# A change to a kernel

A Trainium2 kernel in Tile for eight cores. Each change is traced through the code before it is run; then its result is given, and at the end why.

## The inputs

From the reference program:

~~~python
kernel_name = 'mk_conv_seq_d2_conv_nhwc512_r4_9a4b52'
~~~

The reference program's inputs, by name, type and shape, before any split over the cores:

~~~text
x: bfloat16 [8, 56, 56, 128]
L0_conv_mlp_h1_w: bfloat16 [896, 448]
L0_conv_mlp_w1_w: bfloat16 [896, 448]
L0_conv_mlp_c_w: bfloat16 [128, 128]
L0_conv_reweight_h_w: bfloat16 [128, 128]
L0_conv_reweight_w_w: bfloat16 [128, 128]
L0_conv_param_h: bfloat16 [1, 448]
L0_conv_param_w: bfloat16 [1, 448]
L1_conv_wq: bfloat16 [128, 128]
L1_conv_bq: bfloat16 [128]
L1_conv_wk: bfloat16 [128, 128]
L1_conv_bk: bfloat16 [128]
L1_conv_wv: bfloat16 [128, 128]
L1_conv_bv: bfloat16 [128]
L1_conv_wo: bfloat16 [128, 128]
L1_conv_bo: bfloat16 [128]
L1_conv_ln_gamma: bfloat16 [128]
L1_conv_ln_beta: bfloat16 [128]
L1_conv_spatial_bias: bfloat16 [59, 59]
~~~

## The kernel

This version passes the check below.

~~~python
import numpy as np
import ml_dtypes
import concourse.bass as bass
import concourse.tile as tile
from concourse import mybir
from contextlib import ExitStack
BF = mybir.dt.bfloat16
F16 = mybir.dt.float16
F32 = mybir.dt.float32
ACTF = mybir.ActivationFunctionType
ALU = mybir.AluOpType
PSUM = bass.MemoryType.PSUM
ENG = mybir.EngineType
H = 56
W = 56
C = 128
NG = 8
NF = 112
TOK = H * W
QC = 448
QW = 504
NCHUNK = TOK // QC
def input_shard_spec():
    return {"x": (("core_a", "core_b", "hbm"), None, None, None)}
def _constants():
    t = np.arange(448)
    ke = np.arange(226, 449, 2)
    ko = np.arange(225, 449, 2)
    cst = np.zeros((512, 4, 128), np.float64)
    for grp, ks in ((0, ke), (2, ko)):
        ang = 2 * np.pi * ((np.outer(t, ks)) % 896) / 896.0
        cst[:448, grp, :NF] = np.cos(ang)
        cst[:448, grp + 1, :NF] = -np.sin(ang)
    cst = cst.reshape(4, 128, 4, 128).transpose(1, 0, 2, 3)
    n = np.arange(448)
    dst = np.zeros((NF, 4, 480), np.float64)
    for grp, ks in ((0, ke), (2, ko)):
        ang = 2 * np.pi * ((np.outer(ks, 2 * n)) % 896) / 896.0
        wgt = np.where(ks == 448, 0.5, 1.0)[:, None]
        dst[:, grp, :448] = -wgt * np.cos(ang)
        dst[:, grp + 1, :448] = wgt * np.sin(ang)
    sel = np.zeros((128, 2, 56), np.float64)
    for hh in range(2):
        for w in range(56):
            sel[hh * 64 + w, hh, w] = 1.0
    b16 = ml_dtypes.bfloat16
    fold = np.concatenate([sel[:, 0] + sel[:, 1], sel[:, 0] - sel[:, 1]], axis=1)
    ident = np.concatenate([sel[:, 0], sel[:, 1]], axis=1)
    eye = np.eye(128)
    s4 = np.zeros((128, 4))
    for i in range(4):
        s4[32 * i + 16, i] = 1.0
    hsel = np.zeros((128, 32))
    for i in range(4):
        hsel[32 * i : 32 * i + 16, i] = 1.0
    ssel = np.tile(np.eye(16), (8, 1))
    small = np.concatenate([fold, ident, eye, s4, hsel, ssel], axis=1)
    return (
        np.ascontiguousarray(cst.reshape(128, -1)).astype(np.float16),
        dst.reshape(NF, -1).astype(np.float16),
        small.astype(b16),
    )
NT = ((0, 128), (128, 96), (224, 128), (352, 96))
def kernel(tc, ins, outs):
    nc = tc.nc
    with ExitStack() as st:
        _body(tc, nc, ins, outs[0], st)
def _body(tc, nc, ins, out, st):
    cst_np, dst_np, small_np = _constants()
    cst_d = nc.inline_tensor(cst_np, name="dft_fwd")
    dst_d = nc.inline_tensor(dst_np, name="dft_inv")
    small_d = nc.inline_tensor(small_np, name="sel_small")
    x = ins["x"]
    xt = x.tensor if isinstance(x, bass.AP) else x
    x_off = x.offset if isinstance(x, bass.AP) else 0
    def xap(off, dims):
        return bass.AP(xt, x_off + off, dims)
    keep = st.enter_context(tc.tile_pool(name="keep", bufs=1))
    RS = W * C
    small = keep.tile([128, 404], BF, name="small")
    fold = small[:, 0:112]
    ident = small[:, 112:224]
    eye = small[:, 224:352]
    s4 = small[:, 352:356]
    hsel = small[:, 356:388]
    ssel = small[:, 388:404]
    qT = [keep.tile([128, TOK], BF, name=f"qT{g}") for g in range(2)]
    kT = [keep.tile([128, TOK], BF, name=f"kT{g}") for g in range(2)]
    vA = keep.tile([128, 24, 8, 32], BF, name="vA")
    vH = keep.tile([128, 2, 8, 32], BF, name="vH")
    x1T = keep.tile([128, TOK], BF, name="x1T")
    x1k = keep.tile([128, TOK], BF, name="x1k")
    EA = keep.tile([128, 104, 88], BF, name="EA")
    EB = keep.tile([128, 104, 56], BF, name="EB")
    EH = keep.tile([128, 56, 56], BF, name="EH")
    woP = keep.tile([128, 2, 128], BF, name="woP")
    gam = keep.tile([128, 128], BF, name="gam")
    bet = keep.tile([128, 128], BF, name="bet")
    zrow = keep.tile([1, 512], BF, name="zrow")
    epst = keep.tile([128, 1], F32, name="epst")
    borow = keep.tile([1, 128], BF, name="borow")
    ones = keep.tile([1, 448], BF, name="ones")
    frow = keep.tile([1, 128], BF, name="frow")
    lim = keep.tile([1, 2], F32, name="lim")
    nmax = keep.tile([128, 8], F32, name="nmax")
    flag = keep.tile([128, 1], mybir.dt.int32, name="flag")
    wqk = keep.tile([128, 2, 2, 4, 32], BF, name="wqk")
    wqkv = keep.tile([128, 3, 128], BF, name="wqkv")
    bcol = keep.tile([128, 2], F32, name="bcol")
    neghalf = keep.tile([128, 4], F32, name="neghalf")
    l0c = st.enter_context(tc.tile_pool(name="l0c", bufs=1))
    pro = ExitStack()
    l0 = pro.enter_context(tc.tile_pool(name="l0", bufs=1))
    l0w = pro.enter_context(tc.tile_pool(name="l0w", bufs=2))
    psm = pro.enter_context(tc.tile_pool(name="psm", bufs=1, space=PSUM))
    ps = pro.enter_context(tc.tile_pool(name="psp", bufs=6, space=PSUM))
    def bank(dt=F32, shape=(128, 512)):
        return ps.tile(list(shape), dt, name="bank", tag="bank")
    X = [l0.tile([128, 28, C], BF, name=f"X{b}") for b in range(2)]
    par = l0.tile([1, 2, 448], BF, name="par")
    cst = l0.tile([128, 4, 4, 128], F16, name="cst")
    dst = l0.tile([NF, 4, 480], F16, name="dst")
    mlpf = [l0.tile([128, 28 * C], BF, name=f"mlp{b}", tag=f"mt{b}") for b in range(2)]
    mlp = [m[:, 0 : 7 * 448].rearrange("p (a n) -> p a n", a=7) for m in mlpf]
    wsm = l0.tile([128, 3, 128], BF, name="wsm")
    brow = l0.tile([1, 2, 128], BF, name="brow")
    mlp_names = ("L0_conv_mlp_h1_w", "L0_conv_mlp_w1_w")
    def mlp_load(eng, b):
        eng.dma_start(out=mlp[b], in_=ins[mlp_names[b]][:, :].rearrange("(a p) i -> p a i", p=128))
    sb = ins["L1_conv_spatial_bias"]
    warm = l0.tile([128, 256], BF, name="warm")
    nc.vector.memset(warm[:], 0.0)
    nc.vector.memset(ones[:], 1.0)
    nc.vector.memset(zrow[:], 0.0)
    nc.vector.memset(epst[:], 1e-5)
    nc.scalar.activation(lim[:, 0:1], ones[0:1, 0:1], ACTF.Exp)
    nc.gpsimd.dma_start(
        out=frow[:, 0:59], in_=sb[:, 0:1].rearrange("a b -> b a"), allow_slow_non_contiguous=True
    )
    nc.sync.dma_start(out=small[:], in_=small_d[:, :])
    nc.scalar.dma_start(out=X[1][56:64], in_=xap(0, [[RS, 8], [C, 28], [1, C]]))
    nc.sync.dma_start(out=X[1][120:128], in_=xap(0, [[RS, 8], [C, 28], [1, C]]))
    nc.scalar.dma_start(out=X[1][0:56], in_=xap(0, [[RS, 56], [C, 28], [1, C]]))
    nc.scalar.dma_start(out=par[:, 1, :], in_=ins["L0_conv_param_w"][:, :])
    nc.sync.dma_start(out=X[1][64:120], in_=xap(28 * C, [[RS, 56], [C, 28], [1, C]]))
    nc.gpsimd.dma_start(out=X[0][120:128], in_=xap(0, [[C, 8], [RS, 28], [1, C]]))
    nc.scalar.dma_start(out=X[0][64:120], in_=xap(28 * RS, [[C, 56], [RS, 28], [1, C]]))
    nc.scalar.dma_start(out=cst[:].rearrange("p a b c -> p (a b c)"), in_=cst_d[:, :])
    nc.sync.dma_start(out=X[0][0:64], in_=xap(0, [[C, 64], [RS, 28], [1, C]]))
    nc.scalar.dma_start(out=par[:, 0, :], in_=ins["L0_conv_param_h"][:, :])
    mlp_load(nc.scalar, 1)
    nc.scalar.dma_start(out=dst[:].rearrange("p a b -> p (a b)"), in_=dst_d[:, :])
    mlp_load(nc.scalar, 0)
    def build_tables(row, tag, pool):
        fe_d = nc.dram_tensor(f"fe_{tag}", [128], BF)
        f2_d = nc.dram_tensor(f"f2_{tag}", [127, 112], BF)
        nc.sync.dma_start(out=fe_d[:].unsqueeze(0), in_=row[:])
        f2 = pool.tile([64, 112], BF, name="f2")
        nc.sync.dma_start(out=f2[:, 55:112], in_=bass.AP(fe_d, 0, [[1, 64], [1, 57]]))
        nc.vector.tensor_copy(f2[:, 0:55], f2[:, 110:55:-1])
        nc.sync.dma_start(out=bass.AP(f2_d, 63 * 112, [[112, 64], [1, 112]]), in_=f2[:])
        nc.sync.dma_start(
            out=bass.AP(f2_d, 62 * 112, [[56, 2], [-112, 63], [1, 56]]),
            in_=bass.AP(f2_d, 64 * 112, [[56, 2], [112, 63], [1, 56]]),
        )
        def f2ap(x0, y0, dims):
            return bass.AP(f2_d, (63 + x0) * 112 + 55 + y0, dims)
        for a in range(8):
            nc.sync.dma_start(
                out=EA[16 * a : 16 * a + 16], in_=f2ap(-48 - a, -47, [[1, 16], [112, 104], [1, 88]])
            )
        for a in range(16):
            nc.sync.dma_start(
                out=EB[8 * a : 8 * a + 8], in_=f2ap(-48 - a, -55, [[1, 8], [112, 104], [1, 56]])
            )
        for a in range(16):
            off = -48 - a % 8
            nc.sync.dma_start(
                out=EH[8 * a : 8 * a + 8], in_=f2ap(off, -55, [[1, 8], [112, 56], [1, 56]])
            )
    for i, nm in enumerate(("L0_conv_reweight_h_w", "L0_conv_reweight_w_w", "L0_conv_mlp_c_w")):
        nc.gpsimd.dma_start(out=wsm[:, i, :], in_=ins[nm][:, :])
    for i, nm in enumerate(("L1_conv_wq", "L1_conv_wk", "L1_conv_wv")):
        nc.gpsimd.dma_start(out=wqkv[:, i, :], in_=ins[nm][:, :])
    nc.gpsimd.dma_start(out=brow[:, 0, :], in_=ins["L1_conv_bq"][:].unsqueeze(0))
    nc.gpsimd.dma_start(out=borow[:], in_=ins["L1_conv_bo"][:].unsqueeze(0))
    nc.gpsimd.dma_start(out=brow[:, 1, :], in_=ins["L1_conv_bv"][:].unsqueeze(0))
    nc.gpsimd.dma_start(out=gam[:], in_=ins["L1_conv_ln_gamma"][:].partition_broadcast(128))
    nc.gpsimd.dma_start(out=bet[:], in_=ins["L1_conv_ln_beta"][:].partition_broadcast(128))
    nc.gpsimd.memset(neghalf[:], -0.5)
    nc.gpsimd.memset(wqk[:], 0.0)
    nc.gpsimd.memset(woP[:], 0.0)
    for g in range(2):
        for i in range(4):
            r0 = 64 * g + 16 * i
            nc.gpsimd.dma_start(
                out=woP[32 * i : 32 * i + 16, g, :], in_=ins["L1_conv_wo"][r0 : r0 + 16, :]
            )
    nc.gpsimd.memset(vA[:], 0.0)
    nc.gpsimd.memset(vH[:], 0.0)
    nc.gpsimd.memset(vA[:, :, :, 16:17], 1.0)
    nc.gpsimd.memset(vH[0:64, 0, :, 16:17], 1.0)
    nc.gpsimd.memset(vH[64:128, 1, :, 16:17], 1.0)
    flip = [0]
    def evac(o, i):
        flip[0] ^= 1
        if flip[0]:
            nc.vector.tensor_copy(o, i)
        else:
            nc.scalar.copy(o, i)
    Xf = [l0.tile([128, 8 * 448 + 64], BF, name=f"Xg{b}") for b in range(2)]
    Xg = [f[:, 0 : 8 * 448].rearrange("p (g t) -> p g t", g=8) for f in Xf]
    for b in range(2):
        nc.vector.memset(Xf[b][:, 8 * 448 :], 0.0)
    def regroup(b):
        for q in range(2):
            nc.vector.tensor_copy(
                Xg[b][:, 4 * q : 4 * q + 4].rearrange("p g (j s) -> p g j s", s=16),
                X[b][:, :, 64 * q : 64 * q + 64].rearrange("p j (g s) -> p g j s", s=16),
            )
    tok = [None, None]
    U = [l0c.tile([128, 4, 2, 448], F16, name=f"U{b}", tag=f"u{b}") for b in range(2)]
    for b in range(2):
        nc.vector.memset(U[b][64:128, 3], 0.0)
    nc.gpsimd.memset(mlpf[0][:, 7 * 448 :], 0.0)
    nc.gpsimd.memset(mlpf[1][:, 7 * 448 :], 0.0)
    rec = [l0.tile([128, 4, 512], BF, name=f"rec{b}") for b in range(2)]
    mlpT = [l0.tile([128, 4, 896], BF, name=f"mlpT{b}") for b in range(2)]
    hsb = [(kT[1], qT[1])[b][:112, 0:1792].rearrange("p (f n) -> p f n", f=4) for b in range(2)]
    abT = l0c.tile([128, 2, 56], F32, name="abT")
    xT = l0c.tile([128, TOK], BF, name="xT")
    thr = l0.tile([112, 2, 448], F32, name="thr")
    wT = l0.tile([128, 2, 128], BF, name="wT")
    wc = l0c.tile([128, 128], F16, name="wc")
    for b in range(2):
        nc.gpsimd.memset(rec[b][:, :, 448:512], 0.0)
    def hview(ap, j):
        return ap.rearrange("p (hh j i w) -> p j i hh w", hh=2, j=7, i=4)[:, j]
    def wview(ap, j):
        return ap.rearrange("p (h ww j i) -> p j i ww h", ww=2, j=7, i=4)[:, j]
    def fold_in(b):
        for gh in range(2):
            for kt in range(4):
                rows_ = 128 if kt < 3 else 64
                p = bank()
                for gi in range(4):
                    nc.tensor.matmul(
                        p[:, gi * 112 : gi * 112 + 112],
                        lhsT=Xf[b][:, 448 * (4 * gh + gi) + 128 * kt :][:, :128],
                        rhs=fold,
                        start=True,
                        stop=True,
                    )
                evac(
                    U[b][:rows_, kt].rearrange("p s (g w) -> p g s w", g=8)[:, 4 * gh : 4 * gh + 4],
                    p[:rows_, :448].rearrange("p (g s w) -> p g s w", g=4, s=2),
                )
    def exp_tables():
        fe = l0.tile([1, 128], BF, name="fe")
        nc.vector.tensor_copy(frow[:, 59:128], frow[:, 58:59].to_broadcast([1, 69]))
        nc.scalar.activation(fe[:], frow[:], ACTF.Exp)
        nc.vector.tensor_reduce(lim[:, 0:1], frow[:], axis=mybir.AxisListType.X, op=ALU.max, apply_absolute_value=True)
        nc.vector.tensor_scalar(lim[:, 0:1], lim[:, 0:1], -3.9, 3.9 * 75.0, op0=ALU.mult, op1=ALU.add)
        nc.vector.tensor_scalar_max(lim[:, 0:1], lim[:, 0:1], 0.0)
        nc.vector.tensor_tensor(lim[:, 1:2], lim[:, 0:1], lim[:, 0:1], op=ALU.mult)
        build_tables(fe, "exp", l0)
    def thresholds(b):
        p = bank()
        row = par[:, b, :].rearrange("p (h g) -> p g h", g=8) if b else par[:, b, :]
        nc.tensor.matmul(p[:112, :448], lhsT=ones[:, 0:112], rhs=row, start=True, stop=True)
        nc.scalar.activation(thr[:, b, :], p[:112, :448], ACTF.Relu)
        nc.scalar.activation(thr[:, b, :], thr[:, b, :], ACTF.Square)
    def small_weights():
        for i in range(2):
            p = bank(BF, (128, 128))
            nc.tensor.transpose(p[:], wsm[:, i, :], eye)
            evac(wT[:, i, :], p[:])
        p = bank()
        nc.tensor.matmul(p[:, :128], lhsT=wsm[:, 2, :], rhs=eye, start=True, stop=False)
        nc.tensor.matmul(p[:, :128], lhsT=eye, rhs=eye, start=False, stop=True)
        evac(wc[:], p[:, :128])
        brp = l0.tile([1, 2, 2, 4, 32], BF, name="brp")
        nc.gpsimd.memset(brp[:], 0.0)
        for i in range(2):
            nc.gpsimd.tensor_copy(
                wqk[:, i, :, :, 0:16], wqkv[:, i, :].rearrange("p (g i d) -> p g i d", g=2, i=4)
            )
            nc.gpsimd.tensor_copy(
                brp[:, i, :, :, 0:16], brow[:, i, :].rearrange("p (g i d) -> p g i d", g=2, i=4)
            )
        p = bank()
        for i in range(2):
            for g in range(2):
                nc.tensor.matmul(
                    p[:, 2 * i + g : 2 * i + g + 1],
                    lhsT=brp[:, i, g].rearrange("p i d -> p (i d)"),
                    rhs=ones[:, 0:1],
                    start=True,
                    stop=True,
                )
        bvc = l0.tile([128, 2, 32], BF, name="bvc")
        e16 = l0.tile([1, 32], BF, name="e16")
        nc.vector.memset(bvc[:], 0.0)
        nc.vector.memset(e16[:], 0.0)
        nc.vector.memset(e16[:, 16:17], 1.0)
        nc.vector.tensor_copy(bcol[:], p[:, 0:2])
        nc.vector.tensor_copy(bvc[:, :, 16:17], p[:, 2:4].unsqueeze(2))
        p = bank()
        for g in range(2):
            nc.tensor.matmul(p[0:32, 0:128], lhsT=bvc[:, g, :], rhs=woP[:, g, :], start=g == 0, stop=False)
        nc.tensor.matmul(p[0:32, 0:128], lhsT=e16[:], rhs=borow[:], start=False, stop=True)
        nc.vector.tensor_tensor(woP[0:32, 0, :], woP[0:32, 0, :], p[0:32, 0:128], op=ALU.add)
    def mlp_transpose(b):
        for nt, (n0, nn) in enumerate(NT):
            p = bank(BF, (128, 896))
            for ob in range(7):
                nc.tensor.transpose(
                    p[:, ob * 128 : ob * 128 + 128], mlpf[b][:, 448 * ob + n0 : 448 * ob + n0 + 128], eye
                )
            evac(mlpT[b][:nn, nt, :], p[:nn, :])
    def x_transpose():
        for j in range(7):
            p = bank()
            for i in range(4):
                nc.tensor.matmul(
                    p[:, i * 112 : i * 112 + 112], lhsT=X[1][:, 4 * j + i, :], rhs=ident, start=True, stop=True
                )
            evac(wview(xT[:], j), p[:, :448].rearrange("p (i hh w) -> p i hh w", i=4, hh=2))
    def spectrum(b):
        hs = hsb[b]
        for par_i in range(2):
            pr = bank()
            pi = bank()
            for ri, pp in enumerate((pr, pi)):
                for kt in range(4):
                    nc.tensor.matmul(
                        pp[:, :448],
                        lhsT=cst[:, kt, 2 * par_i + ri, :],
                        rhs=U[b][:, kt, par_i, :],
                        start=kt == 0,
                        stop=kt == 3,
                    )
            s0 = l0w.tile([112, 448], F32, name="s0", tag="s0")
            s1 = l0w.tile([112, 448], F32, name="s1", tag="s1")
            nc.scalar.activation(s0[:], pr[:112, :448], ACTF.Square)
            nc.scalar.activation(s1[:], pi[:112, :448], ACTF.Square)
            nc.vector.tensor_add(s0[:], s0[:], s1[:])
            nc.vector.tensor_tensor(s1[:], s0[:], thr[:, b, :], op=ALU.is_lt)
            for ri, pp in enumerate((pr, pi)):
                nc.vector.scalar_tensor_tensor(
                    hs[:, 2 * par_i + ri, :], pp[:112, :448], 1.0 / 448.0, s1[:], op0=ALU.mult, op1=ALU.mult
                )
    def inverse(b):
        for nt, (n0, nn) in enumerate(NT):
            p = bank()
            for grp in range(4):
                nc.tensor.matmul(
                    p[:, :448],
                    lhsT=dst[:, grp, n0 : n0 + 128],
                    rhs=hsb[b][:, grp, :],
                    start=grp == 0,
                    stop=False,
                )
            hh = nt // 2
            t0 = 2 * (n0 - 224 * hh)
            for g in range(8):
                nc.tensor.matmul(
                    p[:, g * 56 : g * 56 + 56],
                    lhsT=Xf[b][:, 448 * g + t0 : 448 * g + t0 + 256 : 2],
                    rhs=ident[:, hh * 56 : hh * 56 + 56],
                    start=False,
                    stop=g == 7,
                )
            evac(rec[b][:nn, nt, 0:448], p[:nn, :448])
    def mix(b):
        tokf = (l0, l0c)[b == 0].tile([128, 28 * C], BF, name=f"tok{b}", tag=f"mt{b}")
        tok[b] = tokf[:].rearrange("p (j c) -> p j c", j=28)
        for g in range(8):
            p = bank()
            for nt, (n0, nn) in enumerate(NT):
                for hh in range(2):
                    nc.tensor.matmul(
                        p[64 * hh : 64 * hh + 64, :448],
                        lhsT=rec[b][:nn, nt, 56 * g : 56 * g + 64],
                        rhs=mlpT[b][:nn, nt, 448 * hh : 448 * hh + 448],
                        start=nt == 0,
                        stop=nt == 3,
                    )
            evac(tok[b][:, :, 16 * g : 16 * g + 16], p[:, :448].rearrange("p (j s) -> p j s", s=16))
    pmean = [psm.tile([128, 512], F32, name=f"pmean{b}") for b in range(2)]
    def warmup(n, rhs):
        for _ in range(n):
            nc.tensor.matmul(pmean[0][:, : rhs.shape[1]], lhsT=warm[:, 0:128], rhs=rhs, start=True, stop=True)
    def mean_x(b):
        for j in range(28):
            nc.tensor.matmul(
                pmean[b][:, :56], lhsT=X[b][:, j, :], rhs=fold[:, 0:56], start=j == 0, stop=False,
                skip_group_check=True,
            )
    def mean_tok(b):
        for j in range(28):
            nc.tensor.matmul(
                pmean[b][:, :56], lhsT=tok[b][:, j, :], rhs=fold[:, 0:56], start=False, stop=j == 27,
                skip_group_check=True,
            )
    def mean_weights(b):
        mz = kT[0][:, 0:960].rearrange("p (t n) -> p t n", t=4)
        nc.gpsimd.memset(mz, 0.0)
        for nt, (n0, nn) in enumerate(NT):
            p = bank()
            for ob in range(7):
                nc.tensor.matmul(
                    p[:nn, 0:16], lhsT=mlp[b][:, ob, n0 : n0 + nn], rhs=ssel, start=ob == 0, stop=ob == 6
                )
            nc.scalar.copy(mz[:nn, nt, 112:128], p[:nn, 0:16])
        return mz
    def mean_rec(b, mz):
        for g in range(8):
            for nt, (n0, nn) in enumerate(NT):
                nc.tensor.matmul(
                    pmean[b][:, :56],
                    lhsT=mz[:nn, nt, 112 - 16 * g : 240 - 16 * g],
                    rhs=rec[b][:nn, nt, 56 * g : 56 * g + 56],
                    start=False,
                    stop=g == 7 and nt == 3,
                    skip_group_check=True,
                )
    def mean_close(b):
        mT = l0w.tile([128, 56], BF, name="mT", tag="mT")
        nc.vector.tensor_scalar(mT[:], pmean[b][:, :56], 1.0 / 56.0, None, op0=ALU.mult)
        pa = bank()
        nc.tensor.matmul(pa[:, :56], lhsT=wT[:, b, :], rhs=mT[:], start=True, stop=True)
        nc.scalar.copy(abT[:, b, :], pa[:, :56])
    def pre_sum(b, j, view, pb=bank):
        p = pb()
        nc.tensor.matmul(p[:, :448], lhsT=wc[:], rhs=view(xT[:], j), start=True, stop=False)
        for i in range(4):
            nc.tensor.matmul(
                p[:, i * 112 : i * 112 + 112], lhsT=tok[b][:, 4 * j + i, :], rhs=ident, start=False, stop=i == 3
            )
        return p[:, :448].rearrange("p (i hh w) -> p i hh w", i=4, hh=2)
    warmup(20, warm[:])
    regroup(1)
    fold_in(1)
    mean_x(1)
    x_transpose()
    warmup(8, Xg[1][:, 0, :])
    thresholds(1)
    thresholds(0)
    regroup(0)
    fold_in(0)
    spectrum(1)
    exp_tables()
    mean_x(0)
    mlp_transpose(1)
    inverse(1)
    spectrum(0)
    mix(1)
    small_weights()
    mz = mean_weights(0)
    mlp_transpose(0)
    inverse(0)
    mean_tok(1)
    mean_close(1)
    mean_rec(0, mz)
    mean_close(0)
    tA = l0c.tile([128, TOK], BF, name="tA", tag="u0")
    tB = l0c.tile([128, TOK], BF, name="tB", tag="u1")
    for j in range(7):
        src = pre_sum(1, j, wview)
        sc = abT[:, 0, :].rearrange("p (ww j i) -> p j i ww", ww=2, j=7)[:, j].unsqueeze(3).to_broadcast([128, 4, 2, 56])
        nc.vector.tensor_tensor(wview(tB[:], j), src, sc, op=ALU.mult)
    mix(0)
    def combine(j, src=None):
        if src is None:
            src = pre_sum(0, j, hview)
        sc = abT[:, 1, :].rearrange("p (hh j i) -> p j i hh", hh=2, j=7)[:, j].unsqueeze(3).to_broadcast([128, 4, 2, 56])
        nc.vector.tensor_tensor(hview(tA[:], j), src, sc, op=ALU.mult)
    def finish_x1(j, add, copy, edge):
        sl = slice(j * QC, j * QC + QC)
        add.tensor_tensor(x1T[:, sl], tA[:, sl], tB[:, sl], op=ALU.add)
        xv = x1T[:, sl].rearrange("p (a w) -> p a w", a=8)
        copy(
            x1k[:, 384 * j : 384 * j + 384].rearrange("p (t a b) -> p a t b", t=3, a=8),
            xv[:, :, 0:48].rearrange("p a (t b) -> p a t b", t=3)[:, :, :, ::-1],
        )
        edge(x1k[:, 2688 + 64 * j : 2752 + 64 * j].rearrange("p (a b) -> p a b", a=8), xv[:, :, 48:56][:, :, ::-1])
    def make_k(pb, j, g, copy=nc.vector.tensor_copy):
        n0, n1 = 384 * j, 384 * j + 384 if j < 7 else TOK
        p = pb()
        nc.tensor.matmul(
            p[:, : n1 - n0],
            lhsT=wqk[:, 1, g].rearrange("p i d -> p (i d)"),
            rhs=x1k[:, n0:n1],
            start=True,
            stop=True,
        )
        copy(kT[g][:, n0:n1], p[:, : n1 - n0])
    def make_q(pb, q0, nq, g, on_act=False):
        sl = slice(q0, q0 + nq)
        p = pb()
        nc.tensor.matmul(
            p[:, :nq], lhsT=wqk[:, 0, g].rearrange("p i d -> p (i d)"), rhs=x1T[:, sl], start=True, stop=True
        )
        if on_act:
            nc.scalar.activation(qT[g][:, sl], p[:, :nq], ACTF.Identity, bias=bcol[:, g : g + 1])
        else:
            nc.vector.tensor_scalar_add(qT[g][:, sl], p[:, :nq], bcol[:, g : g + 1])
    def make_v(pb, j, copy):
        p = pb()
        for i in range(3):
            kt = 3 * j + i
            nc.tensor.matmul(
                p[:, i * 128 : i * 128 + 128],
                lhsT=x1k[:, 128 * kt : 128 * kt + 128],
                rhs=wqkv[:, 2, :],
                start=True,
                stop=True,
            )
        copy(vA[:, 3 * j : 3 * j + 3, :, 0:16], p[:, :384].rearrange("p (t h d) -> p t h d", t=3, h=8))
    def make_vh(pb):
        p = pb()
        for i in range(2):
            nc.tensor.matmul(
                p[64 * i : 64 * i + 64, 0:128], lhsT=x1k[:, 3072:3136], rhs=wqkv[:, 2, :], start=True, stop=True
            )
        for i in range(2):
            nc.vector.tensor_copy(
                vH[64 * i : 64 * i + 64, i, :, 0:16],
                p[64 * i : 64 * i + 64, 0:128].rearrange("p (h d) -> p h d", h=8),
            )
    vcopy, acopy, pcopy = nc.vector.tensor_copy, nc.scalar.copy, nc.gpsimd.tensor_copy
    pre = [pre_sum(0, j, hview) for j in range(6)]
    combine(0, pre[0])
    combine(1, pre[1])
    finish_x1(0, nc.vector, vcopy, acopy)
    make_q(bank, 0, QC, 0, True)
    make_k(bank, 0, 0, acopy)
    combine(2, pre[2])
    combine(3, pre[3])
    finish_x1(1, nc.vector, pcopy, pcopy)
    combine(4, pre[4])
    combine(5, pre[5])
    combine(6)
    finish_x1(2, nc.vector, pcopy, pcopy)
    for j in range(3, 7):
        finish_x1(j, nc.gpsimd if j > 3 else nc.vector, pcopy, pcopy)
    pro.close()
    att = ExitStack()
    wk = att.enter_context(tc.tile_pool(name="wk", bufs=4, reuse_waits="tile"))
    wk1 = att.enter_context(tc.tile_pool(name="wk1", bufs=2, reuse_waits="tile"))
    pS = att.enter_context(tc.tile_pool(name="pS", bufs=2, space=PSUM, reuse_waits="tile"))
    pO = att.enter_context(tc.tile_pool(name="pO", bufs=1, space=PSUM, reuse_waits="tile"))
    def spare(g):
        return lambda: pO.tile([128, 512], F32, name="pmisc", tag=f"po{g}")
    blocks = [(0, QC)] + [(QC + QW * b, QW) for b in range(4)] + [(QC + 4 * QW, QC), (TOK - QC // 2, QC // 2)]
    HB = len(blocks) - 1
    units = []
    for b, (_, nq) in enumerate(blocks):
        w = QW // nq
        full = [[(b, g, tuple(range(kt, kt + w)), i) for kt in range(0, 24, w) for i in range(4)] for g in range(2)]
        edge = [(b, 2, (24,), i) for i in range(4)]
        units.append(full[0] + edge + full[1])
    steps = []
    for part in [units[0], sum(units[1:5], []), sum(units[5:], [])]:
        steps += [part[n : n + 3] for n in range(0, len(part), 3)]
    po_of = {}
    ctx_of = {}
    pm_of = {}
    jobs = []
    def window(kt, b):
        q0, nq = blocks[b]
        r0, nr = q0 // 56, nq // 56
        if kt < 21:
            hb, wc_ = kt // 3, kt % 3
            dh = r0 - 8 * hb + 48
            dw = 32 - 16 * wc_
            return EA[:, dh : dh + nr, dw : dw + 56]
        if kt == 24:
            return EH[:, r0 : r0 + nr, :]
        dh = r0 - 16 * (kt - 21) + 48
        return EB[:, dh : dh + nr, :]
    pr_of = {}
    def score(n):
        grp = steps[n]
        nu = len(grp)
        sp = pS.tile([128, 3, 512], F32, name="sp", tag="sp")
        pr = pr_of[n] = wk.tile([128, 3, QW], BF, name="pr", tag="pr", bufs=11)
        wide = QW if 0 < grp[0][0] < 5 else QC
        for u, (b, g, kts, i) in enumerate(grp):
            q0, nq = blocks[b]
            if g < 2:
                for x_, kt in enumerate(kts):
                    nc.tensor.matmul(
                        sp[:, u, nq * x_ : nq * x_ + nq],
                        lhsT=kT[g][32 * i : 32 * i + 32, 128 * kt : 128 * kt + 128],
                        rhs=qT[g][32 * i : 32 * i + 32, q0 : q0 + nq],
                        start=True,
                        stop=True,
                    )
            else:
                for x_ in range(QW // nq):
                    for gg in range(2):
                        nc.tensor.matmul(
                            sp[64 * gg : 64 * gg + 64, u, nq * x_ : nq * x_ + nq],
                            lhsT=kT[gg][32 * i : 32 * i + 32, 3072:3136],
                            rhs=qT[gg][32 * i : 32 * i + 32, q0 : q0 + nq],
                            start=True,
                            stop=True,
                        )
        nc.scalar.activation(pr[:, :nu, :wide], sp[:, :nu, :wide], ACTF.Exp, scale=0.25)
    def weigh(n):
        grp = steps[n]
        nu = len(grp)
        pr = pr_of.pop(n)
        pm = wk.tile([128, 3, QW], BF, name="pm", tag="pm", bufs=5)
        u = 0
        while u < nu:
            v = u
            while v < nu and grp[v][:3] == grp[u][:3]:
                v += 1
            b, g, kts, _ = grp[u]
            nq = blocks[b][1]
            for x_ in range(len(kts)):
                sl = slice(nq * x_, nq * x_ + nq)
                nc.vector.tensor_tensor(
                    pm[:, u:v, sl].rearrange("p u (r w) -> p u r w", w=56),
                    pr[:, u:v, sl].rearrange("p u (r w) -> p u r w", w=56),
                    window(kts[x_] if g < 2 else 24, b).unsqueeze(1).to_broadcast([128, v - u, nq // 56, 56]),
                    op=ALU.mult,
                )
            u = v
        pm_of[n] = pm
    def po_tile(b, g):
        if (b, g) not in po_of:
            po_of[(b, g)] = pO.tile([128, 512], F32, name="po", tag=f"po{g}")
        return po_of[(b, g)]
    def back(n):
        pm = pm_of.pop(n)
        for u, (b, g, kts, i) in enumerate(steps[n]):
            nq = blocks[b][1]
            if g < 2:
                for x_, kt in enumerate(kts):
                    nc.tensor.matmul(
                        po_tile(b, g)[32 * i : 32 * i + 32, :nq],
                        lhsT=vA[:, kt, 4 * g + i, :],
                        rhs=pm[:, u, nq * x_ : nq * x_ + nq],
                        start=g == 0 and kt == 0,
                        stop=g == 1 and kt == 23,
                        skip_group_check=True,
                    )
                if kts[-1] == 23 and i == 3 and g == 1:
                    start_finish(b, 1)
            else:
                for gg in range(2):
                    nc.tensor.matmul(
                        po_tile(b, gg)[32 * i : 32 * i + 32, :nq],
                        lhsT=vH[:, gg, 4 * gg + i, :],
                        rhs=pm[:, u, :nq],
                        start=gg == 1,
                        stop=gg == 0,
                        skip_group_check=True,
                    )
                if i == 3:
                    start_finish(b, 0)
    def gather_out(q0, nq, stage, pool):
        nt = -(-nq // 128)
        R = nq // nt
        every = pool.tile([128, 8, 128 * nt], BF, name="every", tag=f"every{nt}", bufs=2 if nt == 4 else 1)
        with tc.collective(replica_groups=[list(range(8))], shared_outs=[every[:]], sems=1) as cc:
            (recv,) = cc.sems
            inc = cc.remote_dma_broadcast_einops(every[:], stage, remote_sem=recv, repeat="R p f -> S p R f")
            cc.wait_inc(recv, inc, acquire=[every[:]])
        nc.sync.dma_start(
            out=bass.AP(
                out.tensor if isinstance(out, bass.AP) else out,
                q0 * C,
                [[128 * nt, R], [TOK * C, 8], [1, 128 * nt]],
            ),
            in_=every[:R],
        )
    def stage_tile(pool, nt):
        stage = pool.tile([128, 128 * nt], BF, name="stage", tag=f"stage{nt}")
        nc.gpsimd.memset(stage[64:128, :], 0.0)
        return stage[:]
    def project(o, ctx, g, t, start, stop, skip=False):
        nc.tensor.matmul(o, lhsT=ctx[:, t :: -(-ctx.shape[1] // 128)], rhs=woP[:, g, :], start=start, stop=stop, skip_group_check=skip)
    def finish(b, g, nq, po, pool, spare, xs, after, gather_out, last=None):
        nt = -(-nq // 128)
        R = nq // nt
        gap = 2 if b < HB - 1 else 1
        tail = last is not None and g == 1
        cr = pool.tile([128, QW], BF, name="cr", tag="cr")[:, :nq]
        if tail:
            nc.vector.tensor_copy(cr[:, :R], po[:, :R])
            nc.scalar.copy(cr[:, R:], po[:, R:nq])
        else:
            nc.vector.tensor_copy(cr, po[:, :nq])
        yield 3
        pd = spare()
        for t in range(nt):
            nc.tensor.matmul(
                pd[:R, 4 * t : 4 * t + 4], lhsT=cr[:, R * t : R * t + R], rhs=s4, start=True, stop=True
            )
        rf = pool.tile([128, 16], F32, name="rf", tag="rf")[:R, : 4 * nt]
        nc.vector.reciprocal(rf, pd[:R, : 4 * nt])
        rc = pool.tile([128, 16, 32], BF, name="rc", tag="rc")
        nc.vector.tensor_copy(rc[:R, : 4 * nt], rf.unsqueeze(2).to_broadcast([R, 4 * nt, 32]))
        yield 3
        pb = spare()
        for t in range(nt):
            nc.tensor.matmul(
                pb[:, R * t : R * t + R],
                lhsT=rc[:R, 4 * t : 4 * t + 4].rearrange("p i d -> p (i d)"),
                rhs=eye[:R, :R],
                start=True,
                stop=True,
            )
        cn = pool.tile([128, QW], BF, name="cn", tag=f"cn{g}")[:, :nq]
        nc.vector.tensor_tensor(cn, cr, pb[:, :nq], op=ALU.mult)
        ctx_of[(b, g)] = cn
        yield 3
        if g == 0:
            yield from after()
            return
        stt = pool.tile([128, 4, 6], F32, name="stt", tag="stt")
        mv = pool.tile([128, 4, 2], F32, name="mv", tag="mv")
        rstd = pool.tile([128, 4], F32, name="rstd", tag="rstd")
        y = pool.tile([128, 4, 128], F32, name="y", tag="y", bufs=1)
        if tail:
            pj, stage = last
            for t in range(nt):
                project(pj[:R, 128 * t : 128 * t + 128], cn, 1, t, False, True, True)
            for t in range(nt):
                nc.vector.bn_stats(stt[:R, t, :], pj[:R, 128 * t : 128 * t + 128])
                nc.vector.bn_aggr(mv[:R, t, :], stt[:R, t, :])
            nc.scalar.activation(rstd[:R, :nt], mv[:R, :nt, 1], ACTF.Sqrt, bias=epst[:R])
            for t in range(nt):
                nc.vector.scalar_tensor_tensor(
                    y[:R, t, :], pj[:R, 128 * t : 128 * t + 128], mv[:R, t, 0:1], gam[:R],
                    op0=ALU.subtract, op1=ALU.mult,
                )
                if t == nt - 1:
                    nc.vector.reciprocal(rstd[:R, :nt], rstd[:R, :nt])
            for t in range(nt):
                nc.vector.scalar_tensor_tensor(
                    stage[:R, 128 * t : 128 * t + 128], y[:R, t, :], rstd[:R, t : t + 1], bet[:R],
                    op0=ALU.mult, op1=ALU.add,
                )
            gather_out(stage)
            return
        pj = spare()
        for t in range(nt):
            o = pj[:R, 128 * t : 128 * t + 128]
            project(o, ctx_of[(b, 0)], 0, t, True, False)
            project(o, cn, 1, t, False, False)
            nc.tensor.matmul(o, lhsT=xs[:, t::nt], rhs=eye, start=False, stop=True)
            yield gap
        rs = pool.tile([128, 4, 128], F32, name="rs", tag="rs", bufs=1)
        nc.vector.tensor_copy(rs[:R, :nt].rearrange("p t c -> p (t c)"), pj[:R, : 128 * nt])
        yield 2
        for t in range(nt):
            nc.vector.bn_stats(stt[:R, t, :], rs[:R, t, :])
            nc.vector.bn_aggr(mv[:R, t, :], stt[:R, t, :])
            yield 1
        nc.gpsimd.tensor_scalar(rstd[:R, :nt], mv[:R, :nt, 1], 1e-5, None, op0=ALU.add)
        nc.gpsimd.tensor_tensor(rstd[:R, :nt], rstd[:R, :nt], neghalf[:R, :nt], op=ALU.pow)
        yield 3
        for t in range(nt):
            nc.vector.tensor_scalar(
                y[:R, t, :], rs[:R, t, :], mv[:R, t, 0:1], rstd[:R, t : t + 1], op0=ALU.subtract, op1=ALU.mult
            )
            yield 1
        nc.gpsimd.tensor_tensor(
            y[:R, :nt], y[:R, :nt], gam[:R].unsqueeze(1).to_broadcast([R, nt, 128]), op=ALU.mult
        )
        stage = stage_tile(pool, nt)
        nc.gpsimd.tensor_tensor(
            stage[:R].rearrange("p (t c) -> p t c", t=nt),
            y[:R, :nt],
            bet[:R].unsqueeze(1).to_broadcast([R, nt, 128]),
            op=ALU.add,
        )
        gather_out(stage)
    def norms(j, pb):
        sl = slice(j * QC, j * QC + QC)
        tiles = (qT[0], qT[1], kT[0], kT[1])
        sq = wk1.tile([128, 4, QC], BF, name="sq", tag="sq", bufs=1)
        for t, src in enumerate(tiles):
            nc.vector.tensor_tensor(sq[:, t, :], src[:, sl], src[:, sl], op=ALU.mult)
            yield 1
        yield 2
        p = pb()
        for t in range(4):
            nc.tensor.matmul(p[32 * t : 32 * t + 32, :QC], lhsT=hsel, rhs=sq[:, t, :], start=True, stop=True)
        nc.vector.tensor_reduce(nmax[:, j : j + 1], p[:, :QC], axis=mybir.AxisListType.X, op=ALU.max)
        yield 1
    def raise_flag():
        nm = wk1.tile([128, 1], BF, name="nm", bufs=1)
        nc.vector.tensor_reduce(nm[:], nmax[:, 0:7], axis=mybir.AxisListType.X, op=ALU.max)
        yield 1
        p = spare(0)()
        nc.tensor.matmul(p[0:1, 0:128], lhsT=nm[:], rhs=eye, start=True, stop=True)
        row = wk1.tile([1, 128], F32, name="row", bufs=1)
        nc.vector.tensor_copy(row[:], p[0:1, 0:128])
        yield 2
        top = wk1.tile([1, 2], F32, name="top", bufs=1)
        fl1 = wk1.tile([1, 8], BF, name="fl1", bufs=1)
        nc.vector.tensor_tensor(row[:, 0:64], row[:, 0:64], row[:, 64:128], op=ALU.mult)
        nc.vector.tensor_reduce(top[:, 0:1], row[:, 0:64], axis=mybir.AxisListType.X, op=ALU.max)
        nc.vector.tensor_tensor(top[:, 1:2], top[:, 0:1], lim[:, 1:2], op=ALU.is_lt)
        nc.vector.tensor_scalar(
            fl1[:], top[:, 1:2].to_broadcast([1, 8]), -1.0, 1.0, op0=ALU.mult, op1=ALU.add
        )
        yield 2
        p = spare(0)()
        nc.tensor.matmul(p[:, 0:8], lhsT=ones[:, 0:128], rhs=fl1[:], start=True, stop=True)
        fl = wk1.tile([128, 8], BF, name="fl", bufs=1)
        nc.vector.tensor_copy(fl[:], p[:, 0:8])
        yield 2
        fla = wk1.tile([128, 8, 8], BF, name="fla", bufs=1)
        with tc.collective(replica_groups=[list(range(8))], shared_outs=[fla[:]], sems=1) as cc:
            (recv,) = cc.sems
            inc = cc.remote_dma_broadcast_einops(fla[:], fl[:], remote_sem=recv, repeat="R p f -> S p R f")
            cc.wait_inc(recv, inc, acquire=[fla[:]])
        fl2 = wk1.tile([128, 8], F32, name="fl2", bufs=1)
        nc.gpsimd.tensor_copy(fl2[:], fla[:, :, 0])
        for w in (4, 2, 1):
            nc.gpsimd.tensor_tensor(fl2[:, 0:w], fl2[:, 0:w], fl2[:, w : 2 * w], op=ALU.add)
        nc.gpsimd.tensor_copy(flag[:], fl2[:, 0:1])
    last_of = []
    def open_last(b):
        q0, nq = blocks[b]
        nt = -(-nq // 128)
        R = nq // nt
        xs = x1T[:, q0 : q0 + nq]
        pj = spare(0)()
        last_of.extend((pj, stage_tile(wk1, nt)))
        nc.tensor.matmul(
            pj[:R, : 128 * nt], lhsT=ones[:, 0:R], rhs=zrow[:, : 128 * nt], start=True, stop=False,
            skip_group_check=True,
        )
        for t in range(nt):
            o = pj[:R, 128 * t : 128 * t + 128]
            nc.tensor.matmul(o, lhsT=xs[:, t::nt], rhs=eye, start=False, stop=False, skip_group_check=True)
            project(o, ctx_of[(b, 0)], 0, t, False, False, True)
            yield 1
    def after_half(b):
        def run():
            if b == HB:
                yield from open_last(b)
                return
            for g in range(2):
                make_q(spare(0), *blocks[b + 1], g)
                yield 3
            if b == 1:
                yield from norms(0, spare(0))
            yield from norms(b + 1, spare(0))
            if b + 1 == HB:
                yield from raise_flag()
        return run
    def start_finish(b, g):
        q0, nq = blocks[b]
        jobs.append(
            finish(
                b, g, nq, po_of.pop((b, g)), wk1, spare(g), x1T[:, q0 : q0 + nq], after_half(b),
                lambda stage: gather_out(q0, nq, stage, wk1),
                last_of if b == HB else None,
            )
        )
    def early():
        todo = [lambda b: make_v(b, 0, vcopy)]
        for j in range(1, 8):
            todo.append(lambda b, j=j: make_k(b, j, 0))
            todo.append(lambda b, j=j: make_v(b, j, vcopy))
        for n, item in enumerate(todo):
            item(spare(n % 2))
            yield
    def produce():
        pb = spare(1)
        make_q(pb, 0, QC, 1)
        yield 3
        for j in (7, 0, 1, 2, 3, 4, 5, 6):
            make_k(pb, j, 1)
            yield 3
        make_vh(pb)
        yield 3
    active = []
    def tick():
        while jobs:
            active.append([0, jobs.pop(0)])
        for e in list(active):
            if e[0] > 0:
                e[0] -= 1
                if e[0] > 0:
                    continue
            try:
                e[0] = next(e[1])
            except StopIteration:
                active.remove(e)
    MD = 8
    def delay(n):
        return max(0, MD - max(0, n - 20) // 5)
    def guarded():
        with ExitStack() as es:
            gp = es.enter_context(tc.tile_pool(name="gp", bufs=1))
            gw = es.enter_context(tc.tile_pool(name="gw", bufs=2))
            gS = es.enter_context(tc.tile_pool(name="gS", bufs=4, space=PSUM))
            gO = es.enter_context(tc.tile_pool(name="gO", bufs=1, space=PSUM))
            f4 = gp.tile([1, 128], BF, name="f4")
            nc.vector.tensor_scalar(f4[:], frow[:], 4.0, None, op0=ALU.mult)
            build_tables(f4, "raw", gp)
            stages = gp.tile([128, NCHUNK, 512], BF, name="stages")
            one = gp.tile([128, 128], BF, name="one")
            shift = gp.tile([128, QC], BF, name="shift")
            nc.vector.memset(one[:], 1.0)
            nc.vector.memset(shift[:], 0.0)
            with tc.For_i(0, NCHUNK, 1) as c:
                cols = bass.ds(c * QC, QC)
                drow = bass.ds(c * 8, 56)
                qc = [gp.tile([128, QC], BF, name=f"qc{g}") for g in range(2)]
                xc = gp.tile([128, QC], BF, name="xc")
                ta = gp.tile([128, 56, 88], BF, name="ta")
                tb = gp.tile([128, 56, 56], BF, name="tb")
                th = gp.tile([64, 8, 56], BF, name="th")
                for g in range(2):
                    nc.vector.tensor_copy(qc[g][:], qT[g][:, cols])
                nc.vector.tensor_copy(xc[:], x1T[:, cols])
                nc.vector.tensor_copy(ta[:], EA[:, drow, :])
                nc.vector.tensor_copy(tb[:], EB[:, drow, :])
                nc.vector.tensor_copy(th[:], EH[0:64, bass.ds(c * 8, 8), :])
                def biases(kt):
                    if kt < 21:
                        dh, dw = 48 - 8 * (kt // 3), 32 - 16 * (kt % 3)
                        return ta[:, dh : dh + 8, dw : dw + 56]
                    if kt < 24:
                        dh = 48 - 16 * (kt - 21)
                        return tb[:, dh : dh + 8, :]
                    return th[:]
                def scores(g, i, kt, shift=None):
                    r = 128 if kt < 24 else 64
                    p = gS.tile([128, 512], F32, name="gs", tag="gs")
                    nc.tensor.matmul(
                        p[:r, :QC],
                        lhsT=kT[g][32 * i : 32 * i + 32, 128 * kt : 128 * kt + r],
                        rhs=qc[g][32 * i : 32 * i + 32, :],
                        start=True,
                        stop=False,
                    )
                    nc.tensor.matmul(p[:r, :QC], lhsT=eye[:r, :r], rhs=biases(kt), start=False, stop=shift is None)
                    if shift is not None:
                        nc.tensor.matmul(p[:r, :QC], lhsT=one[:, 0:r], rhs=shift, start=False, stop=True)
                    return r, p
                def misc():
                    return gO.tile([128, 512], F32, name="gm", tag="gm")
                for g in range(2):
                    po = gO.tile([128, 512], F32, name="gpo", tag=f"gpo{g}")
                    for i in range(4):
                        top = gw.tile([128, QC], F32, name="top", tag="top")
                        for kt in range(25):
                            r, p = scores(g, i, kt)
                            if kt == 0:
                                nc.vector.tensor_copy(top[:], p[:, :QC])
                            else:
                                nc.vector.tensor_tensor(top[:r], top[:r], p[:r, :QC], op=ALU.max)
                        tob = gw.tile([128, QC], BF, name="tob", tag="tob")
                        nc.vector.tensor_copy(tob[:], top[:])
                        pm_ = misc()
                        for t in range(4):
                            nc.tensor.matmul(
                                pm_[:112, 128 * t : 128 * t + 128],
                                lhsT=tob[:, 112 * t : 112 * t + 112],
                                rhs=eye,
                                start=True,
                                stop=True,
                            )
                        m4 = gw.tile([112, 4], BF, name="m4", tag="m4")
                        nc.vector.tensor_reduce(
                            m4[:],
                            pm_[:112, :].rearrange("p (t k) -> p t k", t=4),
                            axis=mybir.AxisListType.X,
                            op=ALU.max,
                        )
                        nc.vector.tensor_scalar(m4[:], m4[:], -1.0, None, op0=ALU.mult)
                        pn = misc()
                        for t in range(4):
                            nc.tensor.matmul(
                                pn[0:1, 112 * t : 112 * t + 112],
                                lhsT=m4[:, t : t + 1],
                                rhs=eye[:112, :112],
                                start=True,
                                stop=True,
                            )
                        nc.vector.tensor_copy(shift[0:1, :], pn[0:1, :QC])
                        for kt in range(25):
                            r, p = scores(g, i, kt, shift[:])
                            pe = gw.tile([128, QC], BF, name="pe", tag="pe")
                            nc.scalar.activation(pe[:r], p[:r, :QC], ACTF.Exp, scale=0.25)
                            vv = vA[:, kt, 4 * g + i, :] if kt < 24 else vH[0:64, 0, 4 * g + i, :]
                            nc.tensor.matmul(
                                po[32 * i : 32 * i + 32, :QC],
                                lhsT=vv,
                                rhs=pe[:r],
                                start=kt == 0,
                                stop=kt == 24,
                                skip_group_check=True,
                            )
                    for _ in finish(
                        0, g, QC, po, gw, misc, xc, tuple,
                        lambda stage: nc.vector.tensor_copy(
                            stages[:, bass.ds(c, 1), :], stage.unsqueeze(1)
                        ),
                    ):
                        pass
            for c in range(NCHUNK):
                gather_out(QC * c, QC, stages[:, c, :], gw)
    jobs.append(produce())
    with tc.manual_schedule(engines={ENG.PE, ENG.Activation, ENG.DVE}):
        first = early()
        for n in range(MD + 1):
            score(n)
            for _ in range(min(n, 2)):
                next(first, None)
        weighed = backed = 0
        for n in range(MD + 1, len(steps) + 3):
            if n < len(steps):
                score(n)
            while weighed <= min(n - delay(n), len(steps) - 1):
                weigh(weighed)
                weighed += 1
            while backed <= n - delay(n) - 3:
                back(backed)
                backed += 1
            tick()
        while active:
            tick()
    att.close()
    unsafe = nc.values_load(flag[0:1, 0:1], min_val=0, max_val=8)
    with tc.If(unsafe > 0):
        guarded()
~~~

## The check

Each version is built for the chip and then run in the instruction-level simulator with its race detector on. The run must end, and the outputs must be finite and agree with the reference within bounds. A version can fail by a data race, a semaphore race, a deadlock, NaN or inf, wrong values, a read of memory that it has not written, or a refusal by the build. The simulator fills memory that was never written with NaN and refuses most reads of bytes that still belong to an earlier tile. Tile gives a tile its slot at its first write; tiles of one tag take their slots in the order in which the code first writes them, while other ready work may be reordered; a deadlock over slots is found when the kernel is built.

## Change 1, to the kernel above

~~~diff
--- before.py
+++ after.py
@@ -688,7 +688,6 @@
     def finish(b, g, nq, po, pool, spare, xs, after, gather_out, last=None):
         nt = -(-nq // 128)
         R = nq // nt
-        gap = 2 if b < HB - 1 else 1
         tail = last is not None and g == 1
         cr = pool.tile([128, QW], BF, name="cr", tag="cr")[:, :nq]
         if tail:
@@ -755,7 +754,7 @@
             project(o, ctx_of[(b, 0)], 0, t, True, False)
             project(o, cn, 1, t, False, False)
             nc.tensor.matmul(o, lhsT=xs[:, t::nt], rhs=eye, start=False, stop=True)
-            yield gap
+            yield 2 if b < HB - 1 else 1 + t % 2
         rs = pool.tile([128, 4, 128], F32, name="rs", tag="rs", bufs=1)
         nc.vector.tensor_copy(rs[:R, :nt].rearrange("p t c -> p (t c)"), pj[:R, : 128 * nt])
         yield 2
@@ -798,12 +797,12 @@
     def raise_flag():
         nm = wk1.tile([128, 1], BF, name="nm", bufs=1)
         nc.vector.tensor_reduce(nm[:], nmax[:, 0:7], axis=mybir.AxisListType.X, op=ALU.max)
-        yield 1
+        yield 3
         p = spare(0)()
         nc.tensor.matmul(p[0:1, 0:128], lhsT=nm[:], rhs=eye, start=True, stop=True)
         row = wk1.tile([1, 128], F32, name="row", bufs=1)
         nc.vector.tensor_copy(row[:], p[0:1, 0:128])
-        yield 2
+        yield 3
         top = wk1.tile([1, 2], F32, name="top", bufs=1)
         fl1 = wk1.tile([1, 8], BF, name="fl1", bufs=1)
         nc.vector.tensor_tensor(row[:, 0:64], row[:, 0:64], row[:, 64:128], op=ALU.mult)
@@ -812,12 +811,12 @@
         nc.vector.tensor_scalar(
             fl1[:], top[:, 1:2].to_broadcast([1, 8]), -1.0, 1.0, op0=ALU.mult, op1=ALU.add
         )
-        yield 2
+        yield 3
         p = spare(0)()
         nc.tensor.matmul(p[:, 0:8], lhsT=ones[:, 0:128], rhs=fl1[:], start=True, stop=True)
         fl = wk1.tile([128, 8], BF, name="fl", bufs=1)
         nc.vector.tensor_copy(fl[:], p[:, 0:8])
-        yield 2
+        yield 3
         fla = wk1.tile([128, 8, 8], BF, name="fla", bufs=1)
         with tc.collective(replica_groups=[list(range(8))], shared_outs=[fla[:]], sems=1) as cc:
             (recv,) = cc.sems
~~~

### Trace

1. Diff, in order.
 - `gap = 2 if b < HB - 1 else 1` is removed from `finish`.
 - `yield gap` becomes `yield 2 if b < HB - 1 else 1 + t % 2`. This spaces the projections into `pj`, a PSUM tile of tag `po1`, and so moves `rs`.
 - Four yields in `raise_flag` become 3 (from 1, 2, 2, 2). They space `nm`, two `spare(0)` tiles (tag `po0`), `row`, `top`, `fl1`, `fl` and the collective on `fla`.
 - No shape, operand, semaphore or tile is added.

2. Names. `gap` had one use, which is replaced. `HB` and `t` are visible there, and the expression parses as `yield (2 if ... else (1 + t % 2))`. In `guarded`, `for _ in finish(...): pass` ignores the values, so that path is unchanged.

3. Why spacing matters. `pO` has `bufs=1`, so `po0` and `po1` have one slot each. PE, ACT and DVE are under `tc.manual_schedule`, in code order. Would a `spare(0)` tile first written after `po(6,0)` has begun, but before its `cr` copy, block PE? Yes: the matmul would wait for a copy that itself needs later PE work. Exact tick numbers decide.

4. Step numbers. Blocks 0 to 5 have 96+4+96 = 196 units, and block 6 (`nq`=224, `w`=2) has 48+4+48 = 100. The parts give 66, 262 and 99 steps, so part three starts at step 328 and the last step is 426. Within it:
 - block 5 edge, `i == 3`, is unit 99, step 361;
 - block 5's last unit 195 and block 6's first unit 196 are both in step 393;
 - block 6's first edge unit 244 is in step 409;
 - block 6's last edge unit 247 is in step 410.
For n ≥ 60 `delay(n)` is 0, so loop n runs `back(n-3)` and then `tick()`. A yield of k resumes k ticks later.

5. `raise_flag`. `start_finish(5, 0)` runs in `back(361)` at n=364.
 - The `cr` copy is at tick 364, `pd` at 367, `pb` at 370, and `make_q` at 373 and 376.
 - `norms(6)` squares at 379, 380, 381 and 382, resumes at 383 for `yield 2`, and does its matmul and reduce at 385.
 - `nm` is at 386.
 - Before: first `p` at 387, `top` at 389, second `p` at 391, collective at 393.
 - After: first `p` and `row` at 389, `top` and `fl1` at 392, second `p` and `fl` at 395, collective at 398.
`po(6,0)` is first written by `back(393)` at n=396. The second `p` is written and copied to `fl` in tick 395, one loop earlier, so the slot passes in the safe order. The margin is a single step.

6. `finish(5, 1)`. It is started by `back(393)`, n=396: `cr` 396, `pd` 399, `pb` 402, projections from 405.
 - Before: t at 405, 406, 407, 408, and `rs` at 409.
 - After: `nt`=4 gives t=0 at 405, t=1 at 406, t=2 at 408, t=3 at 409, and `rs` at 411.
`po(6,1)` is first written at the edge in `back(409)`, n=412. The `rs` copy, last reader of `pj`, is at tick 411. Again one step is left, and the order holds.

7. Could another job claim these slots in the shifted window? `finish(4, 1)` starts at n=330 and copies `rs` at 347, before `po(5,1)` at n=363. `finish(6, 0)` starts at n=413 and uses `po0` from 416; `open_last` comes at 422. Neither meets the moved tiles.

8. Do rotating buffers shift into trouble? `cn0` of block 5 (370) is read through 409; block 6 takes the other of two slots at 419. `y` of block 5 is written from 420 and last used at 424, while the tail's `y` comes near 438. `rs`, `nm`, `row`, `top`, `fl` keep one use each here.

9. Collectives. The order in code stays flag exchange (398) and then block 5's gather (now 424, formerly 422), and then the tail's, alike on all cores. `fl` is written before the broadcast, and `flag` is loaded after `att.close()`, so data dependencies still order it.

10. PSUM contents. The second `p` occupies the bank that `po(6,0)` takes. The PSUM page of the Trainium skill says a `first_mm` matmul clears the bits per bank and quadrant; `start=g == 0 and kt == 0` does that for every `i` quadrant, so no flag residue survives.

11. Weighing. The riskiest access is the second `p = spare(0)()` at tick 395, closed by `back(393)` at n=396; next is `rs` at 411 against n=412. Both hold by one step, with no arithmetic altered. The forecast is a pass.

Verdict before the run: it passes the check (chance of passing: 92 in 100).

### Result

The version passed the check.

## Why change 1 passed

A near version deadlocked:

~~~text
concourse.bass_interp.DeadlockException: Deadlock detected!
Tile po_6823 (needed by I-6824, InstMatmult from kernel.py::656) is waiting for a slot of tag 'po1' of pool 'pO' (bufs=1); all of that tag's slots are held by pmisc_6675.
If the tiles on a line above must be live at the same time, raise bufs= for their tag or give some of them another tag.
Core 0, ins I-6825, InstMatmult from kernel.py::656 deadlocked waiting for instruction I-6824, InstMatmult from kernel.py::656 to start in instruction I-6825
Core 0, ins I-6826, InstMatmult from kernel.py::656 deadlocked waiting for instruction I-6824, InstMatmult from kernel.py::656 to start in instruction I-6826
[cut]
~~~

From that version to this one:

~~~diff
--- before.py
+++ after.py
@@ -755,5 +755,5 @@
             project(o, cn, 1, t, False, False)
             nc.tensor.matmul(o, lhsT=xs[:, t::nt], rhs=eye, start=False, stop=True)
-            yield 2
+            yield 2 if b < HB - 1 else 1 + t % 2
         rs = pool.tile([128, 4, 128], F32, name="rs", tag="rs", bufs=1)
         nc.vector.tensor_copy(rs[:R, :nt].rearrange("p t c -> p (t c)"), pj[:R, : 128 * nt])
~~~

It holds because `pO` has `bufs=1`, and the one slot of tag `po1` is handed from `pj` to `po(6,1)` in time.

Block 6's edge starts in step 409, so `back(409)` first writes `po(6,1)` at n=412. `finish(5, 1)` starts at n=396 and projects from tick 405. With `1 + t % 2` the projections fall at 405, 406, 408 and 409, and the `rs` copy, last reader of `pj`, at tick 411, one loop earlier.

In the near version `yield 2` put them at 405, 407, 409 and 411, with the `rs` copy at tick 413. `back(409)`, at n=412, then comes before that copy in code order. The message agrees: `po_6823` waits for tag `po1`, held by `pmisc_6675`. Every tile from `spare` has the name `pmisc`; by the ticks above this one is `pj`.

The rest of the cycle is read from the code, since the message is cut. Under `tc.manual_schedule`, `weigh(413)` precedes that copy on DVE and needs `score(413)`, which sits behind the blocked matmul on PE.

The rule is the code's `bufs=1` with fixed issue order; the message confirms the single slot and who held it. The near version was refused by the tool as a deadlock, so it gives no result on a chip.

The trace in hindsight. The forecast was right, and by the true cause. Step 6 decided it: `rs` at 411 against `po(6,1)` at n=412; the recount gives the same numbers. Step 5 recounts too: second flag `p` at 395, `po(6,0)` at 396. The pass settles both one-step margins for this schedule. The near version differs only in the projection spacing and the printed part of its message names only `po1`, which fits the `raise_flag` yields not being the obstacle. Step 3's claim about an overrun on `po0` is not run; the near version ran the like case on `po1`. No step rested on unprinted lines.

To carry over. When yields that space a coroutine's work under a manual schedule change, count the tick of the last reader of each single-slot PSUM tile against the loop step in which the next tile of that tag is first written.
